# A change to a kernel

A Trainium2 kernel in Tile for eight cores. Each change is traced through the code before it is run; then its result is given, and at the end why.

## The inputs

From the reference program:

~~~python
kernel_name = 'mk_hybrid_d1_jaxref_r8_c45269'
~~~

The reference program's inputs, by name, type and shape, before any split over the cores:

~~~text
L0_attn_a_x: bfloat16 [4, 512, 128]
L0_attn_a_W: bfloat16 [400, 128]
L0_attn_b_Wi: bfloat16 [128, 128]
L0_attn_b_Wf: bfloat16 [128, 128]
L0_attn_b_Wg: bfloat16 [128, 128]
L0_attn_b_conv_i: bfloat16 [128, 4]
L0_attn_b_conv_f: bfloat16 [128, 4]
L0_attn_b_g_norm_weight: bfloat16 [128]
L0_attn_b_Wo: bfloat16 [128, 128]
L0_ffn_gate_w: bfloat16 [8, 128]
L0_ffn_expert_bias: bfloat16 [8]
L0_ffn_w1: bfloat16 [8, 128, 352]
L0_ffn_w2: bfloat16 [8, 352, 128]
L0_ffn_w3: bfloat16 [8, 128, 352]
~~~

## The kernel

This version passes the check below.

~~~python
import numpy as np
import ml_dtypes
from contextlib import ExitStack
import concourse.bass as bass
import concourse.tile as tile
from concourse import mybir
BF, F16, F32 = mybir.dt.bfloat16, mybir.dt.float16, mybir.dt.float32
U32, I32 = mybir.dt.uint32, mybir.dt.int32
A = mybir.AluOpType
AF = mybir.ActivationFunctionType
AX = mybir.AxisListType
PSUM = bass.MemoryType.PSUM
GROUP = [list(range(8))]
EPS = 1e-7
LN_EPS = 1e-5
MAX_F = float(np.exp(72.0))
MAX_RS = 4.0
MIN_NORM, MAX_NORM = 1e-5, 1e37
def input_shard_spec():
    return {"L0_attn_a_x": (("core_a", "core_b"), None, None)}
def _consts():
    i = np.arange(128)
    u, s = i[:, None], i[None, :]
    ident = np.eye(128)
    cen = np.eye(128) - 1.0 / 128
    m1 = ((u > 63) & (u <= s)).astype(float) - ((u <= 63) & (u > s)).astype(float)
    h = np.repeat((i > 63).astype(float)[:, None], 128, 1)
    return np.concatenate([ident, cen, -m1, h, np.ones((128, 128))], 1).astype(ml_dtypes.bfloat16)
def _parity():
    out = []
    for p in range(2):
        u = np.arange(128)[:, None]
        tok = 2 * np.arange(64)[None, :] + p
        pref = (u <= tok).astype(float)
        m1 = ((u > 63) & (u <= tok)).astype(float) - ((u <= 63) & (u > tok)).astype(float)
        h = np.repeat((u > 63).astype(float), 64, 1)
        one, z = np.ones((128, 64)), np.zeros((128, 64))
        out.append(np.concatenate([m1, h, z, m1, pref, one, z, pref], 1))
    return np.stack(out, 1).astype(ml_dtypes.bfloat16)
def _maskbits():
    u = np.arange(128)[:, None]
    out = np.full((128, 2, 198), 0x7FFFFFFF, np.uint32)
    low = np.full((128, 2, 2), MIN_NORM, np.float32)
    low[0, 0, 0] = 3e-8
    out[:, :, 196:198] = low.view(np.uint32)
    for p in range(2):
        tok = 2 * np.arange(64)[None, :] + p
        out[:, p, 0:64] = np.where(u <= tok, 0x7FFFFFFF, 0)
        out[:, p, 128:192] = (u == tok).astype(np.float32).view(np.uint32)
        for j in range(4):
            out[:, p, 192 + j] = ((np.arange(128) // 8) % 4 == j).astype(np.float32).view(np.uint32)
    return out
def _slow():
    u, j = np.arange(128)[:, None], np.arange(768)[None, :]
    tri = (np.arange(128)[None, :] >= u).astype(float)
    hm = (u // 8 == np.arange(16)[None, :]).astype(float)
    tab = np.concatenate([np.zeros((128, 384)), tri, np.ones((128, 384)), hm], 1).astype(ml_dtypes.bfloat16)
    msk = np.stack([np.where(j - 256 <= 2 * u + p, 0.0, -1e30) for p in range(2)]).astype(ml_dtypes.bfloat16)
    return tab, msk
def kernel(tc, ins, outs):
    nc = tc.nc
    g = {k[3:]: v for k, v in ins.items()}
    x_d, out = g["attn_a_x"], outs[0]
    V, S, G, T = nc.vector, nc.scalar, nc.gpsimd, nc.tensor
    cst_d = nc.inline_tensor(_consts(), name="cst_tab")
    par_d = nc.inline_tensor(_parity(), name="par_tab")
    mb_d = nc.inline_tensor(_maskbits(), name="mb_tab")
    slow_tab, slow_msk = _slow()
    st_d = nc.inline_tensor(slow_tab, name="slow_tab")
    sm_d = nc.inline_tensor(slow_msk, name="slow_msk")
    ET = mybir.EngineType
    with ExitStack() as ctx:
        ctx.enter_context(tc.manual_schedule(engines={ET.PE, ET.Activation, ET.DVE, ET.Pool, ET.SP}))
        cp = ctx.enter_context(tc.tile_pool(name="cp", bufs=1))
        us = ctx.enter_context(tc.tile_pool(name="us", bufs=4))
        fh = ctx.enter_context(tc.tile_pool(name="fh", bufs=3))
        ps = ctx.enter_context(tc.tile_pool(name="ps", bufs=1, space=PSUM))
        pre = [""]
        sb = lambda shape, dt, name: cp.tile(shape, dt, name=pre[0] + name)
        psS = lambda name: ps.tile([128, 512], F32, name=name, tag="S", bufs=4)
        psM = lambda name, shape=(128, 512), dt=F32: ps.tile(list(shape), dt, name=name, tag="M", bufs=1)
        psO = lambda name, shape=(128, 512), dt=F32: ps.tile(list(shape), dt, name=name, tag="O", bufs=3)
        cst = sb([128, 640], BF, "cst")
        S.dma_start(out=cst[:, 0:256], in_=cst_d[:, 0:256])
        w_n = sb([100, 4, 128], BF, "w_n")
        nc.sync.dma_start(out=w_n[:], in_=g["attn_a_W"].rearrange("(p k) c -> p k c", k=4))
        xn = sb([128, 4, 128], BF, "xn")
        nc.sync.dma_start(out=xn[:], in_=x_d[0].rearrange("(k p) c -> p k c", p=128))
        junk = sb([128, 512], BF, "junk")
        V.memset(junk[:], 0.0)
        S.preload_act_table_set("natural_log_exp_and_others")
        def warm(n, dst=None):
            if dst is None:
                dst = psS("warm")[:]
            for _ in range(n):
                T.matmul(dst, junk[:, 0:128], junk[:, 0:dst.shape[-1]], start=True, stop=True)
        warm(6)
        pid = nc.partition_id()
        par_i = pid % 2
        mb2 = sb([128, 2, 198], U32, "mb2")
        nc.sync.dma_start(out=mb2[:], in_=mb_d[:])
        nc.sync.dma_start(out=cst[:, 256:640], in_=cst_d[:, 256:640])
        par2 = sb([128, 2, 512], BF, "par2")
        nc.sync.dma_start(out=par2[:], in_=par_d[:])
        gw_n = sb([8, 128], BF, "gw_n")
        nc.sync.dma_start(out=gw_n[:], in_=g["ffn_gate_w"][:, :])
        xo = sb([128, 2, 128], BF, "xo")
        nc.sync.dma_start(out=xo[:], in_=x_d[0].rearrange("(t i q) c -> q i t c", t=2, q=2)[bass.ds(par_i, 1)].rearrange("o i t c -> (o i) t c"))
        ebias = sb([128, 8], BF, "ebias")
        nc.sync.dma_start(out=ebias[:], in_=g["ffn_expert_bias"].rearrange("(o e) -> o e", o=1).broadcast_to([128, 8]))
        w1t = sb([128, 8, 384], BF, "w1t")
        w3t = sb([128, 8, 384], BF, "w3t")
        w2t = sb([128, 8, 3, 128], BF, "w2t")
        nc.sync.dma_start(out=w1t[:, :, 0:352], in_=g["ffn_w1"].rearrange("e d f -> d e f"))
        nc.sync.dma_start(out=w3t[:, :, 0:352], in_=g["ffn_w3"].rearrange("e d f -> d e f"))
        hw = {}
        for nm in ["Wf", "Wi", "Wg", "Wo"]:
            hw[nm] = sb([128, 128], BF, "h" + nm)
            nc.sync.dma_start(out=hw[nm][:], in_=g["attn_b_" + nm][:, :])
        cb = {}
        for nm in ["conv_f", "conv_i"]:
            cb[nm] = sb([128, 128, 4], BF, "cb" + nm)
            nc.sync.dma_start(out=cb[nm][:], in_=g["attn_b_" + nm].rearrange("(o d) k -> o d k", o=1).broadcast_to([128, 128, 4]))
        gnw = sb([128, 1], BF, "gnw")
        nc.sync.dma_start(out=gnw[:], in_=g["attn_b_g_norm_weight"].rearrange("(d o) -> d o", o=1))
        for c in range(3):
            n = 128 if c < 2 else 96
            nc.sync.dma_start(out=w2t[0:n, :, c, :], in_=g["ffn_w2"][:, c * 128:c * 128 + n, :].rearrange("e f d -> f e d"))
        ident, CEN, M1N, HH, ONE = (cst[:, 128 * k:128 * k + 128] for k in range(5))
        one_col = sb([128, 1], F32, "one_col")
        eps_ln = sb([128, 1], F32, "eps_ln")
        mhalf = sb([128, 1], F32, "mhalf")
        one32 = sb([128, 128], F32, "one32")
        KTq = sb([128, 4, 512], F16, "KTq")
        G.memset(KTq[:], 0.0)
        V.memset(one_col[:], 1.0)
        V.memset(eps_ln[:], LN_EPS)
        V.memset(mhalf[:], -0.5)
        V.memset(one32[:], 1.0)
        P1 = sb([128, 16, 128], F16, "P1")
        P5 = sb([128, 16, 128], F16, "P5")
        G.memset(P1[:, :, 0:64], 0.0)
        G.memset(P5[:, :, 0:64], 0.0)
        G.memset(w1t[:, :, 352:384], 0.0)
        G.memset(w3t[:, :, 352:384], 0.0)
        G.memset(w2t[96:128, :, 2, :], 0.0)
        EO = sb([128, 2, 258], F16, "EO")
        G.memset(EO[:, :, 0:2], 0.0)
        def vabs(o, i):
            V.tensor_scalar(out=o.bitcast(U32), in0=i.bitcast(U32), scalar1=0x7FFFFFFF, scalar2=None, op0=A.bitwise_and)
        wps = psM("wps", (128, 4, 128), BF)
        for k in range(4):
            T.transpose(wps[:, k, 0:100], w_n[:, k, :], ident[0:100, 0:100])
        WT = sb([128, 400], BF, "WT")
        S.copy(out=WT[:].rearrange("c (p k) -> c k p", k=4), in_=wps[:, :, 0:100])
        xps = psO("xps", (128, 512), BF)
        for k in range(4):
            T.transpose(xps[:, k * 128:(k + 1) * 128], xn[:, k, :], ident)
        st = sb([128, 4, 6], F32, "st")
        mv = sb([128, 4, 2], F32, "mv")
        rs = sb([128, 4], F32, "rs")
        for k in range(4):
            V.bn_stats(out=st[:, k, :], in_=xn[:, k, :])
        for k in range(4):
            V.bn_aggr(out=mv[:, k, :], in_=st[:, k, :])
        xT = sb([128, 512], BF, "xT")
        V.tensor_copy(out=xT[:], in_=xps[:])
        wc = psS("wc")
        T.matmul(wc[:, 0:400], CEN, WT[:], start=True, stop=True)
        Wh = sb([128, 400], BF, "Wh")
        Wl = sb([128, 400], BF, "Wl")
        S.copy(out=Wh[:], in_=wc[:, 0:400])
        S.activation(out=rs[:], in_=mv[:, :, 1], func=AF.Ln, bias=eps_ln[:])
        S.activation(out=rs[:], in_=rs[:], func=AF.Exp, scale=-0.5)
        tab = sb([128, 198], U32, "tab")
        V.tensor_scalar(out=tab[:], in0=mb2[:, bass.ds(par_i, 1), :].rearrange("p o f -> p (o f)"), scalar1=0x7FFFFFFF,
                        scalar2=None, op0=A.bitwise_and)
        mA = tab[:, 0:128]
        own = tab[:, 128:192].bitcast(F32)
        mq = tab[:, 192:196].bitcast(F32)
        low = tab[:, 196:198].bitcast(F32)
        dgr = sb([128, 4, 64], F32, "dgr")
        V.tensor_tensor(out=dgr[:], in0=own.unsqueeze(1).broadcast_to([128, 4, 64]),
                        in1=rs[:].unsqueeze(2).broadcast_to([128, 4, 64]), op=A.mult)
        V.tensor_tensor(out=Wl[:], in0=wc[:, 0:400], in1=Wh[:], op=A.subtract)
        prs = sb([128, 512], BF, "prs")
        G.tensor_copy(out=prs[:], in_=par2[:, bass.ds(par_i, 1), :].rearrange("p o f -> p (o f)"))
        DA, DB, PA, PB = (prs[:, 128 * k:128 * k + 128] for k in range(4))
        kps, qps, rps = psS("kps"), psS("qps"), psM("rps")
        xqT = xT[:].rearrange("c (i q) -> c q i", q=2)[:, bass.ds(par_i, 1), :].rearrange("c o i -> c (o i)")
        T.matmul(qps[:, 0:256], Wh[:, 0:128], xqT, start=True, stop=False)
        T.matmul(kps[:], Wh[:, 128:256], xT[:], start=True, stop=False)
        gwT = sb([128, 8], F32, "gwT")
        gp = psO("gwp", (128, 8), BF)
        T.transpose(gp[:], gw_n[:], ident[0:8, 0:8])
        gb = sb([128, 8], BF, "gb")
        S.copy(out=gb[:], in_=gp[:])
        gc = psO("gwc", (128, 8))
        T.matmul(gc[:], CEN, gb[:], start=True, stop=True)
        S.copy(out=gwT[:], in_=gc[:])
        T.matmul(rps[:, 0:256], one32[:], dgr[:].rearrange("p a b -> p (a b)"), start=True, stop=True)
        T.matmul(qps[:, 0:256], Wl[:, 0:128], xqT, start=False, stop=True)
        T.matmul(kps[:], Wl[:, 128:256], xT[:], start=False, stop=True)
        rr = sb([128, 256], F32, "rr")
        S.copy(out=rr[:], in_=rps[:, 0:256])
        for q in (0, 1, 2, 3):
            S.copy(out=KTq[32 * q:32 * q + 32, q, :], in_=kps[32 * q:32 * q + 32, :])
        QT = sb([128, 4, 256], F16, "QT")
        Qs = sb([128, 256], F16, "Qs")
        V.tensor_tensor(out=Qs[:], in0=qps[:, 0:256], in1=rr[:], op=A.mult)
        for j in range(4):
            V.tensor_scalar(out=QT[:, j, :], in0=Qs[:], scalar1=mq[:, j:j + 1], scalar2=None, op0=A.mult)
        es = sb([128, 4], F32, "es")
        rs2 = sb([128, 4], F32, "rs2")
        rs3 = sb([128, 4], F32, "rs3")
        G.tensor_tensor(out=rs2[:], in0=rs[:], in1=rs[:], op=A.mult)
        G.tensor_tensor(out=rs3[:], in0=rs2[:], in1=rs[:], op=A.mult)
        V.reciprocal(out=es[:], in_=rs[:])
        G.tensor_scalar(out=es[:], in0=es[:], scalar1=EPS, scalar2=None, op0=A.mult)
        vg = [psO("vg%d" % i, (128, 2, 256)) for i in range(2)]
        for k in range(4):
            o = vg[k // 2][:, k % 2, 0:144]
            T.matmul(o, xT[:, k * 128:(k + 1) * 128], Wh[:, 256:400], start=True, stop=False)
            T.matmul(o, xT[:, k * 128:(k + 1) * 128], Wl[:, 256:400], start=False, stop=True)
        z = sb([128, 4, 16], F32, "z")
        az = sb([128, 4, 16], F32, "az")
        lg = sb([128, 4, 16], F32, "lg")
        lh = sb([128, 4, 16], BF, "lh")
        ll = sb([128, 4, 16], BF, "ll")
        fx = sb([128, 160], F32, "fx")
        f2 = fx[:, 0:64].rearrange("p (k h) -> p k h", k=4)
        e2 = fx[:, 64:160].rearrange("p (c h) -> p c h", c=6)
        Vf = sb([128, 4, 16, 9], F32, "Vf")
        Vh = sb([128, 4, 16, 9], BF, "Vh")
        Vl = sb([128, 4, 16, 9], BF, "Vl")
        f2r = sb([128, 4, 16], F32, "f2r")
        ok = sb([128, 64], F32, "ok")
        okn = sb([128, 2, 2, 16], F32, "okn")
        okr = sb([128, 4], F32, "okr")
        okm = sb([128, 2], BF, "okm")
        def fold(n):
            G.tensor_tensor(out=ok[:, 0:n // 2], in0=ok[:, 0:n // 2], in1=ok[:, n // 2:n], op=A.mult)
        def ok_exponents():
            G.tensor_scalar(out=ok[:], in0=fx[:, 0:64], scalar1=MAX_F, scalar2=None, op0=A.is_le)
            G.tensor_scalar(out=okr[:], in0=rs[:], scalar1=MAX_RS, scalar2=None, op0=A.is_le)
            fold(64)
            fold(32)
        def ok_norms(t, norm):
            G.tensor_scalar(out=okn[:, t, 0], in0=norm, scalar1=MAX_NORM, scalar2=None, op0=A.is_le)
            G.tensor_scalar(out=okn[:, t, 1], in0=norm, scalar1=low[:, t:t + 1], scalar2=None, op0=A.is_ge)
            for b in range(2):
                G.tensor_tensor(out=ok[:, 0:16], in0=ok[:, 0:16], in1=okn[:, t, b], op=A.mult)
        def ok_sum(o):
            fold(16)
            fold(8)
            G.tensor_tensor(out=ok[:, 0:4], in0=ok[:, 0:4], in1=okr[:], op=A.mult)
            G.tensor_tensor(out=okm[:], in0=ok[:, 0:2], in1=ok[:, 2:4], op=A.mult)
            T.matmul(o, ONE, okm[:], start=True, stop=True)
        def values():
            for i in range(2):
                V.tensor_tensor(out=z[:, 2 * i:2 * i + 2], in0=vg[i][:, :, 128:144],
                                in1=rs[:, 2 * i:2 * i + 2].unsqueeze(2).broadcast_to([128, 2, 16]), op=A.mult)
            vabs(az[:], z[:])
            S.activation(out=az[:], in_=az[:], func=AF.Exp, scale=-1.0)
            S.activation(out=az[:], in_=az[:], func=AF.Ln, bias=one_col[:])
            yield
            V.scalar_tensor_tensor(out=lh[:], in0=z[:], scalar=0.0, in1=az[:], op0=A.min, op1=A.subtract)
            V.scalar_tensor_tensor(out=lg[:], in0=z[:], scalar=0.0, in1=az[:], op0=A.min, op1=A.subtract)
            V.tensor_tensor(out=ll[:], in0=lg[:], in1=lh[:], op=A.subtract)
            yield
            fe = psM("fe")
            T.matmul(fe[:, 0:64], M1N, lh[:].rearrange("p a b -> p (a b)"), start=True, stop=False)
            T.matmul(fe[:, 0:64], M1N, ll[:].rearrange("p a b -> p (a b)"), start=False, stop=True)
            combos = [[(DA, 0), (PB, 1)], [(DB, 1)],
                      [(HH, 0), (ONE, 1), (PA, 2), (PB, 3)], [(HH, 1), (PA, 2), (PB, 3)], [(DA, 2), (PB, 3)], [(DB, 3)]]
            for ci, cl in enumerate(combos):
                mm = [(m, l[:, k, :]) for (m, k) in cl for l in (lh, ll)]
                for n_, (m, r) in enumerate(mm):
                    T.matmul(fe[:, 64 + 16 * ci:80 + 16 * ci], m, r, start=(n_ == 0), stop=(n_ == len(mm) - 1))
            S.activation(out=fx[:], in_=fe[:, 0:160], func=AF.Exp)
            yield
            V.tensor_tensor(out=f2r[:], in0=f2, in1=rs3[:].unsqueeze(2).broadcast_to([128, 4, 16]), op=A.mult)
            G.tensor_tensor(out=Vf[:, :, :, 8], in0=f2, in1=rs2[:].unsqueeze(2).broadcast_to([128, 4, 16]), op=A.mult)
            for i in range(2):
                for k in (2 * i, 2 * i + 1):
                    V.tensor_tensor(out=Vf[:, k, :, 0:8], in0=vg[i][:, k % 2, 0:128].rearrange("p (h d) -> p h d", d=8),
                                    in1=f2r[:, k, :].unsqueeze(2).broadcast_to([128, 16, 8]), op=A.mult)
                V.tensor_copy(out=Vh[:, 2 * i:2 * i + 2], in_=Vf[:, 2 * i:2 * i + 2])
                G.tensor_tensor(out=Vl[:, 2 * i:2 * i + 2], in0=Vf[:, 2 * i:2 * i + 2], in1=Vh[:, 2 * i:2 * i + 2], op=A.subtract)
            ok_exponents()
            yield
        Pt = [sb([128, 16, 128], F16, "P0"), P1] + [sb([128, 16, 128], F16, "P%d" % i) for i in (2, 3, 4)] + [P5]
        CB = [(0, 0, 128, True), (1, 64, 128, True), (0, 128, 256, False), (1, 128, 256, False),
              (2, 128, 256, True), (3, 192, 256, True)]
        O = {}
        ORDER = [(0, 0), (0, 1), (2, 0), (1, None), (2, 1), (3, 0), (3, 1), (4, 0), (4, 1), (5, None)]
        sc_t = {}
        def scores_pe(ci, h2):
            kb, c0, c1, masked = CB[ci]
            res = []
            for b in range(2):
                s_ = psS("s")
                qs = (2 * b, 2 * b + 1) if h2 is None else (2 * h2 + b,)
                n = 4 * (c1 - c0)
                for i, q in enumerate(qs):
                    T.matmul(s_[:, i * n:(i + 1) * n], KTq[:, q, kb * 128:(kb + 1) * 128], QT[:, :, c0:c1], start=True, stop=True)
                res.append(s_)
            return res
        us_t = {}
        def scores_abs(g_, b, eng="V"):
            kb, c0, c1, masked = CB[ORDER[g_][0]]
            n = c1 - c0
            nh = 512 // n
            if g_ not in us_t:
                us_t[g_] = us.tile([128, 1024], F32, name="u")
            ub, src = us_t[g_][:, 512 * b:512 * b + 512], sc_t[g_][b]
            if eng == "A":
                S.activation(out=ub, in_=src[:], func=AF.Abs)
            elif masked:
                m = mA[:, 0:n].unsqueeze(1).broadcast_to([128, nh, n])
                V.tensor_tensor(out=ub.rearrange("p (j n) -> p j n", n=n).bitcast(U32),
                                in0=src[:].rearrange("p (j n) -> p j n", n=n).bitcast(U32), in1=m, op=A.bitwise_and)
            else:
                vabs(ub, src[:])
        def scores_sq(g_, half=None):
            ci, h2 = ORDER[g_]
            kb, c0, c1, masked = CB[ci]
            n = c1 - c0
            h0, nh = (0, 16) if h2 is None else (8 * h2, 8)
            u = us_t[g_][:]
            if half is not None:
                nh //= 2
                h0 += half * nh
                u = u[:, 512 * half:512 * half + 512]
            S.activation(out=Pt[ci][:, h0:h0 + nh, 128 - n:128], in_=u.rearrange("p (h n) -> p h n", n=n),
                         func=AF.Square, bias=es[:, kb:kb + 1])
        def pv(g_, half=None):
            ci, h2 = ORDER[g_]
            kb = CB[ci][0]
            hs = list(range(16) if h2 is None else range(8 * h2, 8 * h2 + 8))
            if half is not None:
                hs = hs[half * len(hs) // 2:(half + 1) * len(hs) // 2]
            for h in hs:
                o = O[ci // 2][:, ci % 2, h * 9:h * 9 + 9]
                T.matmul(o, Pt[ci][:, h, :], Vh[:, kb, h, :], start=True, stop=False)
                T.matmul(o, Pt[ci][:, h, :], Vl[:, kb, h, :], start=False, stop=True)
        x1 = [sb([128, 128], F32, "x1_%d" % t) for t in range(2)]
        def combine(t):
            ow = []
            for i in ([0] if t == 0 else [1, 2]):
                o_ = sb([128, 2, 16, 9], F32, "Os%d" % i)
                V.tensor_tensor(out=o_[:].rearrange("p a h d -> p (a h) d"), in0=O[i][:].rearrange("p a (h d) -> p (a h) d", d=9),
                                in1=e2[:, 2 * i:2 * i + 2, :].rearrange("p a h -> p (a h)").unsqueeze(2).broadcast_to([128, 32, 9]), op=A.mult)
                V.tensor_tensor(out=o_[:, 0], in0=o_[:, 0], in1=o_[:, 1], op=A.add)
                ow.append(o_)
                yield
            o_ = ow[0]
            if t == 1:
                V.tensor_tensor(out=o_[:, 0], in0=o_[:, 0], in1=ow[1][:, 0], op=A.add)
            rn = sb([128, 16], F32, "rn%d" % t)
            y = sb([128, 16, 8], F32, "y%d" % t)
            V.reciprocal(out=rn[:], in_=o_[:, 0, :, 8])
            V.tensor_tensor(out=y[:], in0=o_[:, 0, :, 0:8], in1=rn[:].unsqueeze(2).broadcast_to([128, 16, 8]), op=A.mult)
            V.tensor_tensor(out=x1[t][:], in0=y[:].rearrange("p h d -> p (h d)"), in1=xo[:, t, :], op=A.add)
            ok_norms(t, o_[:, 0, :, 8])
            yield
        def slow_attention():
            tb = sb([128, 912], BF, "tb")
            mk = sb([128, 768], BF, "mk")
            nc.sync.dma_start(out=tb[:], in_=st_d[:])
            nc.sync.dma_start(out=mk[:], in_=sm_d[bass.ds(par_i, 1)].rearrange("o p f -> (o p) f"))
            tri = sb([128, 912], F32, "tri")
            V.tensor_copy(out=tri[:], in_=tb[:])
            xh = sb([128, 4, 128], F32, "xh")
            pt = psS("xhT")
            for k in range(4):
                V.tensor_scalar(out=xh[:, k, :], in0=xn[:, k, :], scalar1=mv[:, k, 0:1], scalar2=rs[:, k:k + 1], op0=A.subtract, op1=A.mult)
                T.transpose(pt[:, 128 * k:128 * k + 128], xh[:, k, :], id32[:])
            xhT = sb([128, 512], F32, "xhT")
            V.tensor_copy(out=xhT[:], in_=pt[:])
            W32 = sb([128, 400], F32, "W32")
            V.tensor_copy(out=W32[:], in_=WT[:])
            Q32, K32, V32 = sb([128, 256], F32, "Q32"), sb([128, 512], F32, "K32"), sb([128, 4, 128], F32, "V32")
            pq, pk, pv_ = psS("pq"), psS("pk"), psS("pv")
            T.matmul(pq[:, 0:256], W32[:, 0:128], xhT[:].rearrange("c (i q) -> c q i", q=2)[:, bass.ds(par_i, 1), :].rearrange("c o i -> c (o i)"),
                     start=True, stop=True)
            V.tensor_copy(out=Q32[:], in_=pq[:, 0:256])
            T.matmul(pk[:], W32[:, 128:256], xhT[:], start=True, stop=True)
            V.tensor_copy(out=K32[:], in_=pk[:])
            for k in range(4):
                T.matmul(pv_[:, 128 * k:128 * k + 128], xhT[:, 128 * k:128 * k + 128], W32[:, 256:384], start=True, stop=True)
            V.tensor_copy(out=V32[:].rearrange("p k c -> p (k c)"), in_=pv_[:])
            eps = sb([128, 1], F32, "eps")
            V.memset(eps[:], EPS)
            col = lambda nm: fh.tile([128, 1], F32, name="slow" + nm, bufs=2)
            for h in range(16):
                gl = us.tile([128, 4, 128], F32, name="gl", bufs=2)
                V.tensor_scalar(out=gl[:], in0=lg[:, :, h].unsqueeze(2).broadcast_to([128, 4, 128]), scalar1=-1.0, scalar2=None, op0=A.mult)
                pg = psO("pg")
                for k in range(4):
                    T.matmul(pg[:], gl[:, k, :], tri[:, 384 - 128 * k:896 - 128 * k], start=(k == 0), stop=(k == 3))
                for t in range(2):
                    nk = 256 * (t + 1)
                    qm = fh.tile([128, 128], F32, name="qm", bufs=2)
                    V.tensor_scalar(out=qm[:], in0=Q32[:, 128 * t:128 * t + 128], scalar1=tri[:, 896 + h:897 + h], scalar2=None, op0=A.mult)
                    ps_ = psS("slowS")
                    T.matmul(ps_[:, 0:nk], qm[:], K32[:, 0:nk], start=True, stop=True)
                    zt = us.tile([128, 512], F32, name="zt", bufs=2)
                    zz = zt[:, 0:nk]
                    vabs(zz, ps_[:, 0:nk])
                    S.activation(out=zz, in_=zz, func=AF.Ln, bias=eps[:])
                    V.scalar_tensor_tensor(out=zz, in0=zz, scalar=2.0, in1=pg[:, 0:nk], op0=A.mult, op1=A.add)
                    V.tensor_tensor(out=zz, in0=zz, in1=mk[:, 256 - 256 * t:512], op=A.add)
                    mx, sm = col("mx"), col("sm")
                    V.tensor_reduce(out=mx[:], in_=zz, axis=AX.X, op=A.max)
                    V.tensor_scalar(out=mx[:], in0=mx[:], scalar1=-1.0, scalar2=None, op0=A.mult)
                    S.activation(out=zz, in_=zz, func=AF.Exp, bias=mx[:])
                    V.tensor_reduce(out=sm[:], in_=zz, axis=AX.X, op=A.add)
                    V.reciprocal(out=sm[:], in_=sm[:])
                    pT = psS("slowT")
                    for k in range(nk // 128):
                        T.transpose(pT[:, 128 * k:128 * k + 128], zt[:, 128 * k:128 * k + 128], id32[:])
                    zT = us.tile([128, 512], F32, name="zT", bufs=2)
                    V.tensor_copy(out=zT[:, 0:nk], in_=pT[:, 0:nk])
                    po = psM("slowO", (128, 8))
                    for k in range(nk // 128):
                        T.matmul(po[:], zT[:, 128 * k:128 * k + 128], V32[:, k, 8 * h:8 * h + 8], start=(k == 0), stop=(k == nk // 128 - 1))
                    V.scalar_tensor_tensor(out=x1[t][:, 8 * h:8 * h + 8], in0=po[:], scalar=sm[:], in1=xo[:, t, 8 * h:8 * h + 8], op0=A.mult, op1=A.add)
        ebf = sb([128, 8], F32, "ebf")
        id32 = sb([128, 128], F32, "id32")
        id16 = sb([128, 128], F16, "id16")
        G.tensor_copy(out=ebf[:], in_=ebias[:])
        G.tensor_copy(out=id32[:], in_=ident)
        G.tensor_copy(out=id16[:], in_=ident)
        def rstd(x, nm):
            s6 = sb([128, 6], F32, nm + "s6")
            m2 = sb([128, 2], F32, nm + "m2")
            ve = sb([128, 1], F32, nm + "ve")
            r = sb([128, 1], F32, nm + "r")
            V.bn_stats(out=s6[:], in_=x)
            V.bn_aggr(out=m2[:], in_=s6[:])
            V.tensor_scalar(out=ve[:], in0=m2[:, 1:2], scalar1=LN_EPS, scalar2=None, op0=A.add)
            G.tensor_tensor(out=r[:], in0=ve[:], in1=mhalf[:], op=A.pow)
            return m2, r
        def prologue(x, nm, res):
            M = psM(nm + "M")
            T.transpose(M[:, 0:128], x[:], id32[:])
            xTr = sb([128, 128], F32, nm + "xT")
            S.copy(out=xTr[:], in_=M[:, 0:128])
            m2, r = rstd(x[:], nm)
            T.matmul(M[:, 128:136], xTr[:], gwT[:], start=True, stop=True)
            res.append(M)
            yield
            x16 = sb([128, 128], F16, nm + "x16")
            mx = sb([128, 1], F32, nm + "mx")
            V.tensor_reduce(out=mx[:], in_=M[:, 128:136], axis=AX.X, op=A.max)
            yield
            d = sb([128, 8], F32, nm + "d")
            ex = sb([128, 8], F32, nm + "ex")
            sm = sb([128, 1], F32, nm + "sm")
            V.tensor_scalar(out=d[:], in0=M[:, 128:136], scalar1=mx[:], scalar2=r[:], op0=A.subtract, op1=A.mult)
            if nm == "m0":
                S.activation(out=ex[:], in_=d[:], func=AF.Exp, accum_out=sm[:])
            else:
                th = sb([128, 8], F32, nm + "th")
                S.activation(out=th[:], in_=d[:], func=AF.Tanh, scale=0.5)
            V.tensor_scalar(out=x16[:], in0=x[:], scalar1=m2[:, 0:1], scalar2=r[:], op0=A.subtract, op1=A.mult)
            yield
            if nm != "m0":
                V.tensor_scalar(out=d[:], in0=th[:], scalar1=-1.0, scalar2=1.0, op0=A.mult, op1=A.add)
                V.reciprocal(out=d[:], in_=d[:])
                V.scalar_tensor_tensor(out=ex[:], in0=th[:], scalar=1.0, in1=d[:], op0=A.add, op1=A.mult, accum_out=sm[:])
            sbi = sb([128, 8], F32, nm + "sbi")
            m8 = sb([128, 8], F32, nm + "m8")
            ws = sb([128, 8], F32, nm + "ws")
            rsm = sb([128, 1], F32, nm + "rsm")
            V.scalar_tensor_tensor(out=sbi[:], in0=ebf[:], scalar=sm[:], in1=ex[:], op0=A.mult, op1=A.add)
            V.reciprocal(out=rsm[:], in_=sm[:])
            V.max(out=m8[:], in_=sbi[:])
            V.tensor_scalar(out=ex[:], in0=ex[:], scalar1=rsm[:], scalar2=None, op0=A.mult)
            V.scalar_tensor_tensor(out=ws[:], in0=sbi[:], scalar=m8[:, 1:2], in1=ex[:], op0=A.is_ge, op1=A.mult)
            if nm == "m0":
                S.preload_act_table_set("silu_and_others")
            yield
            dg = fh.tile([128, 8, 128], F16, name="dg", bufs=2)
            for e in (0, 3, 1, 2, 7, 4, 5, 6):
                if nm == "m0" and e in (3, 7):
                    G.tensor_scalar(out=dg[:, e, :], in0=id16[:], scalar1=ws[:, e:e + 1], scalar2=None, op0=A.mult)
                elif nm != "m0" and e in (3, 6, 7):
                    S.activation(out=dg[:, e, :], in_=id16[:], func=AF.Copy, scale=ws[:, e:e + 1])
                else:
                    V.tensor_scalar(out=dg[:, e, :], in0=id16[:], scalar1=ws[:, e:e + 1], scalar2=None, op0=A.mult)
            xs = fh.tile([128, 8, 128], F16, name="xs", bufs=2)
            xp = [psS(nm + "xp") for b in range(2)]
            for b in range(2):
                T.matmul(xp[b][:], x16[:], dg[:, 4 * b:4 * b + 4, :].rearrange("p e n -> p (e n)"), start=True, stop=True)
            yield
            S.copy(out=xs[:, 0:4, :], in_=xp[0][:].rearrange("p (e n) -> p e n", e=4))
            (S.copy if nm == "m1" else V.tensor_copy)(out=xs[:, 4:8, :], in_=xp[1][:].rearrange("p (e n) -> p e n", e=4))
            res[0] = xs
            yield
        def ffn(res, x, xout, nm):
            xs = res[0]
            acc = psO(nm + "acc", (128, 128))
            hhs = {}
            def w2(un):
                for n_ in range(4):
                    e, c = (4 * un + n_) // 3, (4 * un + n_) % 3
                    T.matmul(acc[:], hhs[un][:, n_ * 128:(n_ + 1) * 128], w2t[:, e, c, :],
                             start=(un == 0 and n_ == 0), stop=(un == 5 and n_ == 3))
            abuf = {}
            def up(un):
                ch = [((4 * un + n_) // 3, (4 * un + n_) % 3) for n_ in range(4)]
                abuf[un] = a = [psS(nm + "a%d" % b) for b in range(2)]
                for b, w_ in enumerate((w1t, w3t)):
                    for n_, (e, c) in enumerate(ch):
                        T.matmul(a[b][:, n_ * 128:(n_ + 1) * 128], w_[:, e, c * 128:(c + 1) * 128], xs[:, e, :], start=True, stop=True)
            up(0)
            yield
            for un in range(6):
                if un < 5:
                    up(un + 1)
                if un:
                    w2(un - 1)
                a = abuf[un]
                sl = fh.tile([128, 512], F32, name="sl")
                hhs[un] = fh.tile([128, 512], F16, name="hh")
                S.activation(out=sl[:], in_=a[0][:], func=AF.Silu)
                V.tensor_tensor(out=hhs[un][:], in0=sl[:], in1=a[1][:], op=A.mult)
                yield
            w2(5)
            V.tensor_tensor(out=xout, in0=acc[:], in1=x[:], op=A.add)
            yield
        cw = {}
        wo = sb([128, 128], F16, "wo")
        def hgrn_weights():
            for nm, cn in (("Wf", "conv_f"), ("Wi", "conv_i")):
                cw[nm] = sb([128, 4, 128], F16, "cw" + nm)
                for k in range(4):
                    G.tensor_tensor(out=cw[nm][:, k, :], in0=hw[nm][:], in1=cb[cn][:, :, k], op=A.mult)
            gn32 = sb([128, 1], F32, "gn32")
            G.tensor_scalar(out=gn32[:], in0=gnw[:], scalar1=-0.5, scalar2=None, op0=A.mult)
            G.tensor_scalar(out=wo[:], in0=hw["Wo"][:], scalar1=gn32[:], scalar2=None, op0=A.mult)
        x2 = [sb([128, 128], F32, "x2_%d" % t) for t in range(2)]
        x3 = [sb([128, 128], F32, "x3_%d" % t) for t in range(2)]
        x4 = [sb([128, 128], BF, "x4_%d" % t) for t in range(2)]
        sg = [sb([128, 128], F32, "sg_%d" % t) for t in range(2)]
        hS = sb([128, 512], F32, "hS")
        every = [sb([128, 8, 128 + 2 * t], F16, "every%d" % t) for t in range(2)]
        mines = [sb([128, 128 + 2 * t], F16, "mine%d" % t) for t in range(2)]
        flag = sb([128, 1], I32, "flag")
        fin = [sb([128, 8, 128], BF, "fin%d" % t) for t in range(2)]
        def send(t, cc):
            nm = "l2%d" % t
            m2, r = rstd(x2[t][:], nm)
            yield
            xh = sb([128, 128], F16, nm + "xh")
            V.tensor_scalar(out=xh[:], in0=x2[t][:], scalar1=m2[:, 0:1], scalar2=r[:], op0=A.subtract, op1=A.mult)
            tp = psM(nm + "tp", (128, 512), F16)
            T.transpose(tp[:, 0:128], xh[:], id16[:])
            yield
            mine = mines[t]
            V.tensor_copy(out=mine[:, 0:128], in_=tp[:, 0:128])
            cc.remote_dma_broadcast_einops(every[t][:], mine[:], remote_sem=cc.sems[t], repeat="R p f -> S p R f")
            yield
            gp = psM(nm + "gp")
            T.matmul(gp[:, 0:128], hw["Wg"][:], mine[:, 0:128], start=True, stop=True)
            S.activation(out=sg[t][:], in_=gp[:, 0:128], func=AF.Silu)
            yield
        def hgrn(t, cc):
            nm = "hg%d" % t
            cc.wait_inc(cc.sems[t], 16, acquire=[every[t][:]])
            ev = every[t][:, :, 0:128].rearrange("p (b q) f -> p b q f", q=2)
            V.tensor_copy(out=EO[:, :, 2 + 128 * t:130 + 128 * t], in_=ev[:, bass.ds(pid // 2, 1), :, :].rearrange("p o q f -> p (o q) f"))
            b0 = 2 + 128 * t
            E_ = lambda sh: EO[:, 0, b0 - sh:b0 + 128 - sh]
            O_ = lambda sh: EO[:, 1, b0 - sh:b0 + 128 - sh]
            taps = [[(3, E_(0)), (2, O_(1)), (1, E_(1)), (0, O_(2))], [(3, O_(0)), (2, E_(0)), (1, O_(1)), (0, E_(1))]]
            Th = sb([128, 256], F32, nm + "Th")
            Fg = sb([128, 256], F32, nm + "Fg")
            si = sb([128, 256], F32, nm + "si")
            il = lambda t_: t_[:].rearrange("p (i q) -> p q i", q=2)
            pr = []
            for wn in ("Wf", "Wi"):
                pr.append(psS(nm + wn))
                for q in range(2):
                    for n_, (k, rhs) in enumerate(taps[q]):
                        T.matmul(pr[-1][:, 128 * q:128 * q + 128], cw[wn][:, k, :], rhs, start=(n_ == 0), stop=(n_ == 3))
                yield
            S.activation(out=il(Th), in_=pr[0][:, 0:256].rearrange("p (q i) -> p q i", q=2), func=AF.Tanh, scale=0.5)
            S.activation(out=il(si), in_=pr[1][:, 0:256].rearrange("p (q i) -> p q i", q=2), func=AF.Silu)
            yield
            V.tensor_scalar(out=Fg[:], in0=Th[:], scalar1=0.5, scalar2=0.5, op0=A.mult, op1=A.add)
            V.scalar_tensor_tensor(out=si[:], in0=Th[:], scalar=1.0, in1=si[:], op0=A.subtract, op1=A.mult)
            V.tensor_tensor_scan(out=hS[:, 256 * t:256 * t + 256], data0=Fg[:], data1=si[:],
                                 initial=(0.0 if t == 0 else hS[:, 255:256]), op0=A.mult, op1=A.add)
            yield
            ho = hS[:, 256 * t:256 * t + 256].rearrange("p (i q) -> p q i", q=2)[:, bass.ds(par_i, 1), :].rearrange("p o i -> p (o i)")
            sq = sb([128, 128], F32, nm + "sq")
            o2 = sb([128, 128], F16, nm + "o2")
            S.activation(out=sq[:], in_=ho, func=AF.Square)
            V.tensor_tensor(out=o2[:], in0=ho, in1=sg[t][:], op=A.mult)
            op_ = psS(nm + "op")
            T.matmul(op_[:, 128:129], sq[:], one_col[:], start=True, stop=True)
            T.matmul(op_[:, 0:128], o2[:], wo[:], start=True, stop=True)
            yield
            ve = sb([128, 1], F32, nm + "ve")
            r = sb([128, 1], F32, nm + "r")
            V.tensor_scalar(out=ve[:], in0=op_[:, 128:129], scalar1=0.25 / 128, scalar2=LN_EPS, op0=A.mult, op1=A.add)
            G.tensor_tensor(out=r[:], in0=ve[:], in1=mhalf[:], op=A.pow)
            yield
            V.scalar_tensor_tensor(out=x3[t][:], in0=op_[:, 0:128], scalar=r[:], in1=x2[t][:], op0=A.mult, op1=A.add)
            yield
        def gather_send(t, cc):
            cc.remote_dma_broadcast_einops(fin[t][:], x4[t][:], remote_sem=cc.sems[2 + t], repeat="R p f -> S p R f")
        def gather_out(t, cc):
            cc.wait_inc(cc.sems[2 + t], 16, acquire=[fin[t][:]])
            nc.sync.dma_start(out=out.rearrange("b (t i q) c -> t i b (q c)", t=2, q=2)[t],
                              in_=fin[t][:].rearrange("p (b q) c -> p b (q c)", q=2))
        def mix(*gens, pat):
            for c in pat:
                next(gens[int(c)], None)
            for ge in gens:
                for _ in ge:
                    pass
        G_ = {}
        def run(text):
            for w in text.split():
                if w[0] == "W":
                    for i in range(3):
                        if i not in O:
                            O[i] = psO("O%d" % i, (128, 2, 144))
                    warm(int(w[1:]), O[2][:].rearrange("p a b -> p (a b)"))
                elif w[0] == "R":
                    O[3] = psO("warmO")
                elif w[0] == "w":
                    if 3 not in O:
                        O[3] = psO("warmO")
                    warm(int(w[1:]), O[3][:])
                elif w[0] in "SEQP":
                    half = None
                    if w[-1] in "ab":
                        half, w = "ab".index(w[-1]), w[:-1]
                    gi = int(w[1:].rstrip("x"))
                    if w[0] == "S":
                        sc_t[gi] = scores_pe(*ORDER[gi])
                    elif w[0] == "E":
                        for b in ([0, 1] if half is None else [half]):
                            scores_abs(gi, b, "A" if w[-1] == "x" else "V")
                    elif w[0] == "Q":
                        scores_sq(gi, half)
                    else:
                        for i in range(3):
                            if i not in O:
                                O[i] = psO("O%d" % i, (128, 2, 144))
                        pv(gi, half)
                else:
                    for _ in range(int(w[1:] or 1)):
                        next(G_[w[0]], None)
        r0, r1, r2, r3 = [], [], [], []
        G_.update(v=values(), c=combine(0), p=prologue(x1[0], "m0", r0), d=combine(1), q=prologue(x1[1], "m1", r1))
        run("S0 S1 v E0 S2 Q0 v2 E1 S3 W6 E2x S4 Q1 v")
        hgrn_weights()
        run("E3 S5 Q3 E4 P0 P1 P3 S6 Q2 E5 S7 W2 Q4 E6x S8 W2 P2 c2 P4 Q5 E7a p S9 P5 W2 E7b Q6 p P6 E8a p E8b Q7 P7 w2 E9a E9b Q8 P8 w3 Q9a Q9b p w2")
        run("P9a P9b p d2 p")
        with tc.collective(replica_groups=GROUP, shared_outs=[every[0][:], every[1][:], fin[0][:], fin[1][:]], sems=4) as cc:
            G_.update(f=ffn(r0, x1[0], x2[0][:], "f0"), g=ffn(r1, x1[1], x2[1][:], "f1"), s=send(0, cc), t=send(1, cc), h=hgrn(0, cc), i=hgrn(1, cc))
            run("f d f q f q2 f q2 f2")
            oks = psM("oks")
            ok_sum(oks[:, 0:2])
            V.tensor_scalar(out=mines[1][:, 128:130], in0=oks[:, 0:2], scalar1=127.5, scalar2=None, op0=A.is_le)
            run("q g f2")
            run("g s g2 s g s2 g3")
            run("t h t h w2 h t h w2 t h w2 i i w2 h h")
            G_.update(p=prologue(x3[0], "n0", r2), q=prologue(x3[1], "n1", r3))
            run("w2 i h p i p w2 p i i p w2 i q p p")
            G_.update(f=ffn(r2, x3[0], x4[0][:], "g0"), g=ffn(r3, x3[1], x4[1][:], "g1"))
            run("R f2 q f q2 f q f q f q g f2")
            gather_send(0, cc)
            run("g9")
            gather_send(1, cc)
            V.tensor_reduce(out=flag[:], in_=every[1][:, :, 128:130], axis=AX.XY, op=A.max)
            gather_out(0, cc)
            gather_out(1, cc)
        unsafe = nc.values_load(flag[0:1, 0:1], engines=(ET.PE, ET.Activation, ET.DVE, ET.Pool, ET.SP), min_val=0, max_val=1)
        with tc.If(unsafe > 0):
            pre[0] = "slow_"
            slow_attention()
            with tc.collective(replica_groups=GROUP, shared_outs=[every[0][:], every[1][:], fin[0][:], fin[1][:]], sems=4) as cc:
                for t in range(2):
                    res = []
                    mix(prologue(x1[t], "m%d" % t, res), pat="")
                    mix(ffn(res, x1[t], x2[t][:], "f%d" % t), send(t, cc), pat="0" * 9)
                for t in range(2):
                    res = []
                    mix(hgrn(t, cc), pat="")
                    mix(prologue(x3[t], "n%d" % t, res), pat="")
                    mix(ffn(res, x3[t], x4[t][:], "g%d" % t), pat="")
                    gather_send(t, cc)
                    gather_out(t, cc)
~~~

## The check

Each version is built for the chip and then run in the instruction-level simulator with its race detector on. The run must end, and the outputs must be finite and agree with the reference within bounds. A version can fail by a data race, a semaphore race, a deadlock, NaN or inf, wrong values, a read of memory that it has not written, or a refusal by the build. The simulator fills memory that was never written with NaN and refuses most reads of bytes that still belong to an earlier tile. Tile gives a tile its slot at its first write; tiles of one tag take their slots in the order in which the code first writes them, while other ready work may be reordered; a deadlock over slots is found when the kernel is built.

## Change 1, to the kernel above

~~~diff
--- before.py
+++ after.py
@@ -491,7 +491,7 @@
                 else:
                     V.tensor_scalar(out=dg[:, e, :], in0=id16[:], scalar1=ws[:, e:e + 1], scalar2=None, op0=A.mult)
             xs = fh.tile([128, 8, 128], F16, name="xs", bufs=2)
-            xp = [psS(nm + "xp") for b in range(2)]
+            xp = [psS(nm + "xp"), psS(nm + "xp")] if nm[1] == "0" else [psM(nm + "xp"), psO(nm + "xp")]
             for b in range(2):
                 T.matmul(xp[b][:], x16[:], dg[:, 4 * b:4 * b + 4, :].rearrange("p e n -> p (e n)"), start=True, stop=True)
             yield
@@ -526,6 +526,7 @@
                 sl = fh.tile([128, 512], F32, name="sl")
                 hhs[un] = fh.tile([128, 512], F16, name="hh")
                 S.activation(out=sl[:], in_=a[0][:], func=AF.Silu)
+                yield
                 V.tensor_tensor(out=hhs[un][:], in0=sl[:], in1=a[1][:], op=A.mult)
                 yield
             w2(5)
@@ -572,6 +573,7 @@
             cc.wait_inc(cc.sems[t], 16, acquire=[every[t][:]])
             ev = every[t][:, :, 0:128].rearrange("p (b q) f -> p b q f", q=2)
             V.tensor_copy(out=EO[:, :, 2 + 128 * t:130 + 128 * t], in_=ev[:, bass.ds(pid // 2, 1), :, :].rearrange("p o q f -> p (o q) f"))
+            yield
             b0 = 2 + 128 * t
             E_ = lambda sh: EO[:, 0, b0 - sh:b0 + 128 - sh]
             O_ = lambda sh: EO[:, 1, b0 - sh:b0 + 128 - sh]
@@ -592,6 +594,7 @@
             yield
             V.tensor_scalar(out=Fg[:], in0=Th[:], scalar1=0.5, scalar2=0.5, op0=A.mult, op1=A.add)
             V.scalar_tensor_tensor(out=si[:], in0=Th[:], scalar=1.0, in1=si[:], op0=A.subtract, op1=A.mult)
+            yield
             V.tensor_tensor_scan(out=hS[:, 256 * t:256 * t + 256], data0=Fg[:], data1=si[:],
                                  initial=(0.0 if t == 0 else hS[:, 255:256]), op0=A.mult, op1=A.add)
             yield
@@ -661,23 +664,21 @@
         G_.update(v=values(), c=combine(0), p=prologue(x1[0], "m0", r0), d=combine(1), q=prologue(x1[1], "m1", r1))
         run("S0 S1 v E0 S2 Q0 v2 E1 S3 W6 E2x S4 Q1 v")
         hgrn_weights()
-        run("E3 S5 Q3 E4 P0 P1 P3 S6 Q2 E5 S7 W2 Q4 E6x S8 W2 P2 c2 P4 Q5 E7a p S9 P5 W2 E7b Q6 p P6 E8a p E8b Q7 P7 w2 E9a E9b Q8 P8 w3 Q9a Q9b p w2")
-        run("P9a P9b p d2 p")
+        run("E3 S5 Q3 E4 P0 P1 P3 S6 Q2 E5 S7 W2 Q4 E6x S8 W2 P2 c2 P4 Q5 E7a p S9 P5 W2 E7b Q6 p P6 E8a p E8b Q7 P7 w2 E9a E9b Q8 P8 w1 Q9a Q9b p")
+        run("P9a w1 P9b p d2 p")
         with tc.collective(replica_groups=GROUP, shared_outs=[every[0][:], every[1][:], fin[0][:], fin[1][:]], sems=4) as cc:
             G_.update(f=ffn(r0, x1[0], x2[0][:], "f0"), g=ffn(r1, x1[1], x2[1][:], "f1"), s=send(0, cc), t=send(1, cc), h=hgrn(0, cc), i=hgrn(1, cc))
-            run("f d f q f q2 f q2 f2")
+            run("f f d f f q f f q q q q f f q f f g f f f")
             oks = psM("oks")
             ok_sum(oks[:, 0:2])
             V.tensor_scalar(out=mines[1][:, 128:130], in0=oks[:, 0:2], scalar1=127.5, scalar2=None, op0=A.is_le)
-            run("q g f2")
-            run("g s g2 s g s2 g3")
-            run("t h t h w2 h t h w2 t h w2 i i w2 h h")
+            run("g g s g g s g g s g g s g g g g h g")
             G_.update(p=prologue(x3[0], "n0", r2), q=prologue(x3[1], "n1", r3))
-            run("w2 i h p i p w2 p i i p w2 i q p p")
+            run("R t h h h h t t h h t w2 h h p i i i p i p i i p i w1 p i i q p")
             G_.update(f=ffn(r2, x3[0], x4[0][:], "g0"), g=ffn(r3, x3[1], x4[1][:], "g1"))
-            run("R f2 q f q2 f q f q f q g f2")
+            run("f f q f f q q f f q f f q f f g f f f")
             gather_send(0, cc)
-            run("g9")
+            run("g15")
             gather_send(1, cc)
             V.tensor_reduce(out=flag[:], in_=every[1][:, :, 128:130], axis=AX.XY, op=A.max)
             gather_out(0, cc)
~~~

### Trace

1. The hunks in order.
 - `prologue`: for `m1`/`n1` the two `xp` tiles move from tag S (4 banks) to tag M (1) and tag O (3).
 - `ffn`: a new `yield` between Silu and the multiply into `hhs[un]`.
 - `hgrn`: a new `yield` after the copy into `EO`, and another before the scan.
 - Schedule strings: `w3`, `w2` become `w1`, with a `w1` after `P9a`; the collective's strings are rewritten; `R` moves ahead of all but the first of the `hgrn` steps; `g9` becomes `g15`.

2. Prologue operands. `psM(nm + "xp")` and `psO(nm + "xp")` give [128, 512] F32, one 2 KiB bank each. The matmul writes 512 fp32 columns, which the Trainium skill's PSUM page allows as one bank. The readers are ScalarE copies for `m1` and ScalarE plus VectorE copies for `n1`; both engines may read PSUM. Legal.

3. Does the single M slot block on `m1xp`? Before it, the M slot holds `m1M`. Its last reader is `V.tensor_scalar(out=d[:], in0=M[:, 128:136], ...)` in q3, and `xp` is first written in q5. Next, `oks` takes M after q6, whose `S.copy(out=xs[:, 0:4, :], in_=xp[0]...)` is issued before it. The order of uses is linear, with no cycle.

4. Tag O during the first collective string. `warmO` has its last write at the `w1` after `P9a`; O1 and O2 are read in `d2`. Then `f0acc` is first written at f4 and `m1xp` at q5, while `f1acc` comes after q6. At most three are live, so three slots suffice.

5. Tag S. A two-tile `up` runs ahead: after f2 the live tiles are a(0) and a(1), four banks. f3 issues the multiply that finishes a(0), and f4 writes a(2). A middle trip: f8 writes a(4) after f7's multiply finished a(2). At g1, though, a(4)[1] is still waiting for the multiply in f11, while a(5) is live. Does g1 hang? Its first tile gets a(4)[0], whose Silu was issued in f10. Its second waits for f11's multiply on VectorE. That multiply needs Silu 4 and matmuls that TensorE issued earlier, and nothing ahead of it on VectorE needs g1. TensorE pauses, then continues. No cycle.

6. `fh` tags `sl` and `hh`, 3 slots each. `hhs[un]` is written in the multiply step and read by `w2(un)` in the next step of the same generator. `sl` dies at the multiply. With f and g overlapping only at the end, three slots cover it.

7. Generator counts for `hgrn`. The old body has 7 yields (Wf, Wi, activations, scan, o2, r, x3); two more make 9. h: one in `g g g g h g`, then `h h h h`, `h h`, `h h`, totalling 9, ahead of the first `p` that reads `x3[0]`. i: `i i i`, `i`, `i i`, `i`, `i i` is 9, then `q` reads `x3[1]`. `t` gets 1+2+1 = 4, matching the four yields of `send`. The first `i` comes after the send in the third `t`. All close.

8. Counts for `prologue`, six yields. The m0 generator: four `p` in the long string, then `p`, `d2`, `p`: 6, so `r0[0]` is `xs` before f1. The m1 generator: q1, then `q q q q`, then `q`: 6 before g1. The n0 generator has six `p`. n1 has one `q`, then `q`, `q q`, `q`, `q`: 6 before the `g`. Fine.

9. Counts for `ffn`. The first next runs `up(0)` to yield 1. Each of six `un` trips now has two yields: Silu at step 2+2·un, multiply at step 3+2·un. For un=0 these are 2 and 3, for un=3 they are 8 and 9, for un=5 they are 12 and 13. Step 14 runs `w2(5)` and `V.tensor_tensor(out=xout, in0=acc[:], in1=x[:], op=A.add)`. So 14 nexts are required. The old body needed 1+6+1 = 8, and the old strings supply 6 + 2 = 8.

10. How many f nexts does the new text give? `f f d f f q f f q q q q f f q f f g f f f` groups as 2, 2, 2, 2, 2, 3, which is 13. `run` executes `range(int(w[1:] or 1))`, so a bare `f` is one. The next string, `g g s g g s ...`, has no f, and `G_["f"]` is then replaced by the second-layer generator. Is step 14 drained elsewhere? `mix` drains generators, but only those passed to it in the slow branch. Nothing drains this one, so `x2[0]` receives no write on the main path.

11. Who reads `x2[0]`? The first `s` enters `send(0, cc)`, whose first call is `m2, r = rstd(x2[t][:], nm)`; that begins `V.bn_stats(out=s6[:], in_=x)` over all [128, 128] of `x2[0]`. Could another write supply it? `x2` comes from `sb([128, 128], F32, ...)` with no memset, and its only writer is `ffn` through `xout`. The slow branch writes it later in the code and conditionally. The read therefore meets bytes that no line has written, in every execution.

12. g for comparison: g1, then `g g` four times, `g g g g` and one more `g`: 1+13 = 14, so `x2[1]` is written before `t`. In the second layer f again counts 2+2+2+2+2+3 = 13, so `x4[0]` is unwritten when `gather_send(0, cc)` reads `x4[t][:]`; g has 1+15, enough. The second missing write is the same fault, met later.

13. Remaining schedule points. `R` creates a new `warmO`, first written at `w2`; the old one ended at the earlier `w1`. The `h` ahead of the last `g` places `cc.wait_inc(cc.sems[0], 16, ...)` before it, but `s` has already issued its broadcast in its third step on every core, so all senders precede that wait. `ok_sum` runs after the third `d`, so both `ok_norms` calls precede it.

14. Weighing. Banks, slots and semaphore waits close. The certain fault is the thirteenth f where fourteen are needed: the residual add into `x2[0]` is never emitted, and `bn_stats` in `send(0)` reads memory never written. NaN reaching an output would be a consequence of that read, so the read itself is the forecast failure; a builder refusal of a tile read before its first write is a lesser possibility.

Verdict before the run: it reads memory that it has not written, or goes out of bounds (chance of passing: 3 in 100).

### Result

The version read memory that it had not written, or went out of bounds.

~~~text
concourse.bass_interp.WorkerFailure: Worker process crashed during simulation: 1 (exit code 1), 2 (exit code 1), 3 (exit code 1), 4 (exit code 1), 5 (exit code 1), 6 (exit code 1), 7 (exit code 1), 8 (exit code 1)
Worker 1 raised RuntimeError: Attempt to read data for sbuf tensor x2_0_295 (id: 75) accessed memory that's uninitialized
(The other workers' errors are in this exception's `raised`, and on stderr.)
~~~

## Trying a fix

Steps 9 to 11 found it: `x2_0_295` (id 75) is `x2[0]`, uninitialized when worker 1 reads it, since `f` gets 13 of 14 nexts. Step 12 finds the same shortage for `x4[0]`. Each string needs one closing `f`; the added yields then stay as intended.

~~~diff
--- before.py
+++ after.py
@@ -669,5 +669,5 @@
         with tc.collective(replica_groups=GROUP, shared_outs=[every[0][:], every[1][:], fin[0][:], fin[1][:]], sems=4) as cc:
             G_.update(f=ffn(r0, x1[0], x2[0][:], "f0"), g=ffn(r1, x1[1], x2[1][:], "f1"), s=send(0, cc), t=send(1, cc), h=hgrn(0, cc), i=hgrn(1, cc))
-            run("f f d f f q f f q q q q f f q f f g f f f")
+            run("f f d f f q f f q q q q f f q f f g f f f f")
             oks = psM("oks")
             ok_sum(oks[:, 0:2])
@@ -677,5 +677,5 @@
             run("R t h h h h t t h h t w2 h h p i i i p i p i i p i w1 p i i q p")
             G_.update(f=ffn(r2, x3[0], x4[0][:], "g0"), g=ffn(r3, x3[1], x4[1][:], "g1"))
-            run("f f q f f q q f f q f f q f f g f f f")
+            run("f f q f f q q f f q f f q f f g f f f f")
             gather_send(0, cc)
             run("g15")
~~~

Both `f` generators now get 14 nexts, so `x2[0]` and `x4[0]` are written before their sends. Each last step only runs `w2(5)` and the add, taking no new PSUM or `fh` slot. The counts of `g`, `s`, `t`, `h`, `i` and `q` already close. The main risk is a later fault hidden by the early stop, such as the new PSUM placements or the first `g` crossing with `f`. Chance of passing: 91 in 100.

The patched version passed the check.

The pass confirms that the closing `f` of each string closes the shortage; it does not prove the second hunk alone, since no run stopped on `x4[0]`, and the patched version was not run on a chip. The patch cures the fault by restoring missing work, and gives up no part of the change. The `f` added to the first of the two strings could also stand at the head of the string after it, before its first `s`.

## Why change 1 failed

The rule is in the code: an unconditional reader of a generator's output must come after the `next` call that emits the write. Before the change `ffn` needed 8 calls, and the strings gave each `f` exactly 8 before its send, with none to spare for an added `yield`. A chip would be harmed too: the code shows that the add is missing, so the norm would take leftover SBUF bytes (not run).

The trace in hindsight. Steps 9 and 10 decided it, and step 11 found the first reader. The patched version settles the doubt in step 5 about tag S at `g1`, and the M and O slot doubts of steps 3 and 4, for the build and the simulator only. The second fault of step 12 was not reached in the failing run; the patched version supplies the missing call there. Step 13 gives a wrong reason for the early `h`: `cc.wait_inc` executes nothing at its place, and another core's send is not ordered before a point in this core's program. What waits for the count is the `V.tensor_copy` into `EO`, which reads the acquired buffer. It can finish because each core issues its own broadcast in the third step of `s`, before its `h`, and no such send depends on that copy. The conclusion, that this wait closes, stands.

To carry over. When a `yield` is added to a generator that a schedule string drives by hand, count its yields again and compare them with the letters supplied before the first reader of its output, for each generator made from it.
